# A change to a kernel

A Trainium2 kernel in Tile. Each change is traced through the code before it is run; then its result is given, and at the end why.

## The inputs

From the reference program:

~~~python
kernel_name = 'mk_adj_resnorm_d2_adj_128_c4e846'
def setup_inputs(seed: int = 0):
    np.random.seed(seed)
    _w = jnp.asarray
    def _rec_inputs():
        import jax
        import jax.numpy as jnp
        _gk = jax.random.key(seed)
        x = -0.0003929 + 0.9999 * jax.random.normal(jax.random.fold_in(_gk, 1), (16, 1024, 128), jnp.float32)
        _a = jax.random.bernoulli(jax.random.fold_in(_gk, 2), 0.015625, (1024, 1024))
        _a = jnp.logical_or(_a, jnp.swapaxes(_a, -1, -2))
        _a = jnp.logical_or(_a, jnp.eye(1024, dtype=bool))
        _af = _a.astype(jnp.float32)
        _af = _af * jax.random.uniform(jax.random.fold_in(_gk, 3), (1024, 1024), jnp.float32, 0.05, 0.00012207)
        adj = _af
        return x, adj
    x, adj = _rec_inputs()
    def _L0_gnn_setup():
        import jax, jax.numpy as jnp
        import numpy as np
        key = jax.random.key(seed)
        k1, k2, k3, k4 = jax.random.split(key, 4)
        B, N, F_in, F_out = (16, 8192, 128, 128)
        x = jax.random.normal(k1, (B, N, F_in), dtype=jnp.float32)
        adj = jax.random.uniform(k2, (N, N), dtype=jnp.float32) / N
        stdv = 1.0 / np.sqrt(F_in)
        weight = jax.random.uniform(k3, (F_in, F_out), dtype=jnp.float32, minval=-stdv, maxval=stdv)
        bias = jax.random.uniform(k4, (F_out,), dtype=jnp.float32, minval=-stdv, maxval=stdv)
        return {'x': x, 'adj': adj, 'weight': weight, 'bias': bias}
    _L0_gnn_all = _L0_gnn_setup()
    _L0_gnn_in = {k: v for k, v in _L0_gnn_all.items() if k in ('weight', 'bias', )}
    del _L0_gnn_all
    def _L1_gnn_setup():
        import jax, jax.numpy as jnp
        import numpy as np
        B, N, D = (32, 1024, 128)
        TIME_STEP = 5
        key = jax.random.key(seed)
        ks = jax.random.split(key, 12)
        s2 = 1.0 / np.sqrt(2 * D)
        s1 = 1.0 / np.sqrt(D)
        return {'input': jax.random.normal(ks[0], (B, N, D), jnp.float32), 'in_matrix': jax.random.uniform(ks[1], (N, N), jnp.float32), 'out_matrix': jax.random.uniform(ks[2], (N, N), jnp.float32), 'w3_w': jax.random.normal(ks[3], (D, 2 * D), jnp.float32) * s2, 'w3_b': jnp.zeros((D,), jnp.float32), 'u3_w': jax.random.normal(ks[4], (D, D), jnp.float32) * s1, 'u3_b': jnp.zeros((D,), jnp.float32), 'w4_w': jax.random.normal(ks[5], (D, 2 * D), jnp.float32) * s2, 'w4_b': jnp.zeros((D,), jnp.float32), 'w5_w': jax.random.normal(ks[6], (D, 2 * D), jnp.float32) * s2, 'w5_b': jnp.zeros((D,), jnp.float32), 'u5_w': jax.random.normal(ks[7], (D, D), jnp.float32) * s1, 'u5_b': jnp.zeros((D,), jnp.float32), 'time_step': TIME_STEP}
    _L1_gnn_all = _L1_gnn_setup()
    _L1_gnn_in = {k: v for k, v in _L1_gnn_all.items() if k in ('w3_w', 'w3_b', 'u3_w', 'u3_b', 'w4_w', 'w4_b', 'w5_w', 'w5_b', 'u5_w', 'u5_b', )}
    del _L1_gnn_all
    return {
        "x": x,
        "adj": adj,
        "L0_gnn_weight": _L0_gnn_in["weight"],
        "L0_gnn_bias": _L0_gnn_in["bias"],
        "L1_gnn_w3_w": _L1_gnn_in["w3_w"],
        "L1_gnn_w3_b": _L1_gnn_in["w3_b"],
        "L1_gnn_u3_w": _L1_gnn_in["u3_w"],
        "L1_gnn_u3_b": _L1_gnn_in["u3_b"],
        "L1_gnn_w4_w": _L1_gnn_in["w4_w"],
        "L1_gnn_w4_b": _L1_gnn_in["w4_b"],
        "L1_gnn_w5_w": _L1_gnn_in["w5_w"],
        "L1_gnn_w5_b": _L1_gnn_in["w5_b"],
        "L1_gnn_u5_w": _L1_gnn_in["u5_w"],
        "L1_gnn_u5_b": _L1_gnn_in["u5_b"],
    }
~~~

## The kernel

This version passes the check below.

~~~python
from contextlib import ExitStack
import concourse.bass as bass
import concourse.tile as tile
from concourse import mybir
from concourse.bass import ts
from concourse.masks import make_identity
from concourse._compat import with_exitstack
F32 = mybir.dt.float32
AF = mybir.ActivationFunctionType
ALU = mybir.AluOpType
EPS = 1e-5
STEPS = 5
GROUP = 4
@with_exitstack
def kernel_body(
    ctx: ExitStack,
    tc: tile.TileContext,
    x: bass.AP,
    adj: bass.AP,
    w0: bass.AP,
    b0: bass.AP,
    w3_w: bass.AP,
    w3_b: bass.AP,
    u3_w: bass.AP,
    u3_b: bass.AP,
    w4_w: bass.AP,
    w4_b: bass.AP,
    w5_w: bass.AP,
    w5_b: bass.AP,
    u5_w: bass.AP,
    u5_b: bass.AP,
    out: bass.AP,
):
    nc = tc.nc
    B, N, D = x.shape
    P = 128
    assert D == P and N % P == 0 and B % GROUP == 0
    C = N // P
    HALF = 512
    NH = N // HALF
    CH = HALF // P
    const = ctx.enter_context(tc.tile_pool(name="const", bufs=1))
    ld = ctx.enter_context(tc.tile_pool(name="ld", bufs=3))
    state = ctx.enter_context(tc.tile_pool(name="state", bufs=GROUP + 2))
    work = ctx.enter_context(tc.tile_pool(name="work", bufs=2))
    ps_m = ctx.enter_context(tc.tile_pool(name="ps_m", bufs=2, space=bass.MemoryType.PSUM))
    ps_g = ctx.enter_context(tc.tile_pool(name="ps_g", bufs=4, space=bass.MemoryType.PSUM))
    ps_t = ctx.enter_context(tc.tile_pool(name="ps_t", bufs=2, space=bass.MemoryType.PSUM))
    x_in = {}
    def load_x(b):
        x_in[b] = ld.tile([P, C, D], F32, tag="x", name=f"x_{b}")
        nc.sync.dma_start(x_in[b], x[b].rearrange("(p c) d -> p c d", c=C))
    ident = const.tile([P, P], F32, name="ident")
    make_identity(nc, ident)
    adj_t = const.tile([P, C, N], F32, name="adj_t")
    adj_rows = adj.rearrange("(p c) m -> c p m", c=C)
    for c in range(C):
        raw = ld.tile([P, N], F32, tag="adj", name=f"adj_{c}")
        (nc.sync if c % 2 == 0 else nc.scalar).dma_start(raw, adj_rows[c])
        cols = raw.rearrange("p (q k) -> p k q", k=C)
        for h in range(NH):
            pt = ps_t.tile([P, CH, P], F32, tag="t", name=f"pt_adj_{c}_{h}")
            for k in range(CH):
                nc.tensor.transpose(pt[:, k, :], cols[:, h * CH + k, :], ident)
            dst = adj_t[:, ts(h, CH), ts(c, P)]
            if h % 2 == 0:
                nc.vector.tensor_copy(dst, pt)
            else:
                nc.scalar.copy(dst, pt)
        if c == C // 2:
            load_x(0)
    load_x(1)
    w0_sb = const.tile([P, D], F32, name="w0_sb")
    nc.sync.dma_start(w0_sb, w0)
    b0_bc = const.tile([P, D], F32, name="b0_bc")
    nc.sync.dma_start(b0_bc, bass.AP(tensor=b0.tensor, offset=b0.offset, ap=[[0, P], [1, D]]))
    bias = const.tile([P, 8], F32, name="bias")
    for j, v in enumerate((w3_b, w4_b, w5_b, u3_b, u5_b)):
        nc.scalar.dma_start(bias[:, j : j + 1], v[:, None])
    bz = const.tile([P, 1], F32, name="bz")
    br = const.tile([P, 1], F32, name="br")
    bh = const.tile([P, 1], F32, name="bh")
    nc.vector.tensor_add(bz, bias[:, 0:1], bias[:, 3:4])
    nc.vector.tensor_add(br, bias[:, 1:2], bias[:, 3:4])
    nc.vector.tensor_add(bh, bias[:, 2:3], bias[:, 4:5])
    def gate_weight(w, name):
        cat = w.shape[1] == 2 * D
        rows = work.tile([P, w.shape[1]], F32, tag=f"w{w.shape[1]}", name=f"{name}_rows")
        nc.scalar.dma_start(rows, w)
        if cat:
            both = work.tile([P, D], F32, tag="wsum", name=f"{name}_sum")
            nc.vector.tensor_add(both, rows[:, :D], rows[:, D:])
            rows = both
        pt = ps_t.tile([P, CH, P], F32, tag="t", name=f"pt_{name}")
        nc.tensor.transpose(pt[:, 0, :], rows, ident)
        w_t = const.tile([P, D], F32, name=f"{name}_t")
        nc.vector.tensor_copy(w_t, pt[:, 0, :])
        return w_t
    w3_t = gate_weight(w3_w, "w3")
    w4_t = gate_weight(w4_w, "w4")
    w5_t = gate_weight(w5_w, "w5")
    u3_t = gate_weight(u3_w, "u3")
    u5_t = gate_weight(u5_w, "u5")
    power = const.tile([P, C], F32, name="power")
    nc.vector.memset(power, -0.5)
    rows, res, h_t = {}, {}, {}
    m_t, z_t, rh_t = {}, {}, {}
    def layernorm(y, dst, tag):
        stats = work.tile([P, C, 6], F32, tag="stats", name=f"stats_{tag}")
        mv = work.tile([P, C, 2], F32, tag="mv", name=f"mv_{tag}")
        for c in range(C):
            nc.vector.bn_stats(stats[:, c, :], y[:, c, :])
            nc.vector.bn_aggr(mv[:, c, :], stats[:, c, :])
        rstd = work.tile([P, C], F32, tag="rstd", name=f"rstd_{tag}")
        nc.vector.tensor_scalar(rstd, mv[:, :, 1], EPS, None, ALU.add)
        nc.gpsimd.tensor_tensor(rstd, rstd, power, ALU.pow)
        for c in range(C):
            nc.vector.tensor_scalar(
                dst[:, c, :], y[:, c, :], mv[:, c, 0:1], rstd[:, c : c + 1],
                ALU.subtract, ALU.mult,
            )
    def aggregate(b, s, h):
        src = x_in[b] if s < 0 else rows[b]
        if h == 0:
            m_t[b] = work.tile([P, N], F32, tag="m", name=f"m_{b}_{s}")
        pm = ps_m.tile([P, HALF], F32, tag="m", name=f"pm_{b}_{s}_{h}")
        for c in range(C):
            nc.tensor.matmul(
                pm, src[:, c, :], adj_t[:, c, ts(h, HALF)], start=(c == 0), stop=(c == C - 1)
            )
        nc.scalar.copy(m_t[b][:, ts(h, HALF)], pm)
    def layer0(b):
        xb = x_in.pop(b)
        for c in range(C):
            nc.gpsimd.tensor_add(xb[:, c, :], xb[:, c, :], b0_bc)
        y = work.tile([P, C, D], F32, tag="y", name=f"y0_{b}")
        for h in range(NH):
            pg = ps_g.tile([P, HALF], F32, tag="g", name=f"po_{b}_{h}")
            pg3 = pg.rearrange("p (k d) -> p k d", k=CH)
            for k in range(CH):
                nc.tensor.matmul(
                    pg3[:, k, :], m_t[b][:, ts(h * CH + k, P)], w0_sb, start=True, stop=True
                )
            nc.vector.tensor_add(y[:, ts(h, CH), :], pg3, xb[:, ts(h, CH), :])
        res[b] = state.tile([P, C, D], F32, tag="res", name=f"res_{b}")
        layernorm(y, res[b], f"0_{b}")
        rows[b] = res[b]
    def layer0_transpose(b):
        h_t[b] = state.tile([P, N], F32, tag="h", name=f"h_{b}_in")
        for h in range(NH):
            pt = ps_t.tile([P, CH, P], F32, tag="t", name=f"pt0_{b}_{h}")
            for k in range(CH):
                nc.tensor.transpose(pt[:, k, :], rows[b][:, h * CH + k, :], ident)
            nc.scalar.copy(h_t[b][:, ts(h, HALF)], pt.rearrange("p k q -> p (k q)"))
    def gates(b, s):
        z_t[b] = work.tile([P, N], F32, tag="z", name=f"z_{b}_{s}")
        rh_t[b] = work.tile([P, N], F32, tag="rh", name=f"rh_{b}_{s}")
        u3 = work.tile([P, N], F32, tag="u3", name=f"u3_{b}_{s}")
        for h in range(NH):
            cols = ts(h, HALF)
            pu = ps_g.tile([P, HALF], F32, tag="g", name=f"pu_{b}_{s}_{h}")
            nc.tensor.matmul(pu, u3_t, h_t[b][:, cols], start=True, stop=True)
            nc.scalar.copy(u3[:, cols], pu)
        for w_t, b_t, dst in ((w4_t, br, rh_t[b]), (w3_t, bz, z_t[b])):
            for h in range(NH):
                cols = ts(h, HALF)
                pg = ps_g.tile([P, HALF], F32, tag="g", name=f"pg_{b}_{s}_{h}")
                nc.tensor.matmul(pg, w_t, m_t[b][:, cols], start=True, stop=True)
                nc.vector.tensor_add(dst[:, cols], pg, u3[:, cols])
                nc.scalar.activation(dst[:, cols], dst[:, cols], AF.Sigmoid, bias=b_t)
                if w_t is w4_t:
                    nc.vector.tensor_mul(dst[:, cols], dst[:, cols], h_t[b][:, cols])
    def update(b, s):
        old = h_t[b]
        h_t[b] = state.tile([P, N], F32, tag="h", name=f"h_{b}_{s}")
        hv = work.tile([P, N], F32, tag="hv", name=f"hv_{b}_{s}")
        for h in range(NH):
            cols = ts(h, HALF)
            pg = ps_g.tile([P, HALF], F32, tag="g", name=f"ph_{b}_{s}_{h}")
            nc.tensor.matmul(pg, w5_t, m_t[b][:, cols], start=True, stop=False)
            nc.tensor.matmul(pg, u5_t, rh_t[b][:, cols], start=False, stop=True)
            nc.scalar.activation(hv[:, cols], pg, AF.Tanh, bias=bh)
            nc.vector.tensor_sub(hv[:, cols], hv[:, cols], old[:, cols])
            nc.vector.tensor_mul(hv[:, cols], hv[:, cols], z_t[b][:, cols])
            nc.vector.tensor_add(h_t[b][:, cols], old[:, cols], hv[:, cols])
    def back_to_rows(b, s):
        last = s == STEPS - 1
        if last:
            dst = work.tile([P, C, D], F32, tag="y", name=f"y1_{b}")
        else:
            dst = rows[b] = state.tile([P, C, D], F32, tag="rows", name=f"rows_{b}_{s}")
        for h in range(NH):
            pt = ps_t.tile([P, CH, P], F32, tag="t", name=f"pt_{b}_{s}_{h}")
            for k in range(CH):
                nc.tensor.transpose(pt[:, k, :], h_t[b][:, ts(h * CH + k, P)], ident)
            if last:
                nc.vector.tensor_add(dst[:, ts(h, CH), :], pt, res[b][:, ts(h, CH), :])
            else:
                nc.scalar.copy(dst[:, ts(h, CH), :], pt)
        if last:
            o = work.tile([P, C, D], F32, tag="o", name=f"o_{b}")
            layernorm(dst, o, f"1_{b}")
            nc.gpsimd.dma_start(out[b].rearrange("(p c) d -> p c d", c=C), o)
    units = [
        (g * GROUP + j, s)
        for g in range(B // GROUP)
        for s in range(-1, STEPS)
        for j in range(GROUP)
    ]
    prev = None
    for unit in [*units, None]:
        if unit is not None:
            b, s = unit
            if s < 0 and b + 2 < B:
                load_x(b + 2)
            aggregate(b, s, 0)
        if prev is not None and prev[1] >= 0:
            update(*prev)
        if unit is not None:
            for h in range(1, NH):
                aggregate(b, s, h)
            if s < 0:
                layer0(b)
            else:
                gates(b, s)
        if prev is not None:
            if prev[1] < 0:
                layer0_transpose(prev[0])
            else:
                back_to_rows(*prev)
        prev = unit
_INS = [
    "x", "adj", "L0_gnn_weight", "L0_gnn_bias",
    "L1_gnn_w3_w", "L1_gnn_w3_b", "L1_gnn_u3_w", "L1_gnn_u3_b", "L1_gnn_w4_w", "L1_gnn_w4_b",
    "L1_gnn_w5_w", "L1_gnn_w5_b", "L1_gnn_u5_w", "L1_gnn_u5_b",
]
_OUTS = [((16, 1024, 128), "float32")]
def kernel(**inputs):
    import numpy as _np
    import concourse.bacc as _bacc
    import concourse.tile as _tile
    from concourse import mybir as _mybir
    from concourse.bass_utils import run_bass_kernel_spmd as _run
    nc = _bacc.Bacc("TRN2", target_bir_lowering=False, num_devices=1)
    arrays, args = {}, []
    for name in _INS:
        a = _np.ascontiguousarray(inputs[name])
        arrays[f"in_{name}_dram"] = a
        args.append(nc.dram_tensor(f"in_{name}_dram", a.shape, _mybir.dt.from_np(a.dtype), kind="ExternalInput").ap())
    for i, (shape, dtype) in enumerate(_OUTS):
        dt = _mybir.dt.from_np(_np.dtype(dtype))
        args.append(nc.dram_tensor(f"out_{i}_dram", shape, dt, kind="ExternalOutput").ap())
    with _tile.TileContext(nc) as tc:
        kernel_body(tc, *args)
    r = _run(nc, [arrays], core_ids=[0])
    got = tuple(r.results[0][f"out_{i}_dram"] for i in range(len(_OUTS)))
    return got[0]
~~~

## The check

Each version is built for the chip and then run in the instruction-level simulator with its race detector on. The run must end, and the outputs must be finite and agree with the reference within bounds. A version can fail by a data race, a semaphore race, a deadlock, NaN or inf, wrong values, a read of memory that it has not written, or a refusal by the build. The simulator fills memory that was never written with NaN and refuses most reads of bytes that still belong to an earlier tile. Tile gives a tile its slot at its first write; tiles of one tag take their slots in the order in which the code first writes them, while other ready work may be reordered; a deadlock over slots is found when the kernel is built. The race detector takes semaphore waits and drains, with what follows from them, as order. Queue order serves between TensorE's matmuls and transposes, except in the row-tile case below; on another engine it does not order a compute instruction's write after an earlier compute instruction's read, whatever the distance. It also counts as data races, when nothing orders them, two engines on one PSUM bank and 32-partition quadrant, reads included; two matmuls from different row tiles of one tiling mode into one bank and quadrant; and two Pool instructions in which different Q7 cores both read or both write the same 16 partitions, the cores being counted from each operand's start partition. A wait on an engine's compute instruction covers its earlier compute instructions. Most reads of SBUF or PSUM bytes last written under another tensor's name are refused, padding included.

## Change 1, to the kernel above

~~~diff
--- before.py
+++ after.py
@@ -10,7 +10,7 @@
 ALU = mybir.AluOpType
 EPS = 1e-5
 STEPS = 5
-GROUP = 4
+QUAD = 4
 @with_exitstack
 def kernel_body(
     ctx: ExitStack,
@@ -34,201 +34,357 @@
     nc = tc.nc
     B, N, D = x.shape
     P = 128
-    assert D == P and N % P == 0 and B % GROUP == 0
     C = N // P
-    HALF = 512
-    NH = N // HALF
-    CH = HALF // P
+    HALF = N // 2
+    QT = N // 4
+    CH = C // 2
+    assert D == P and N == 1024 and B % QUAD == 0
+    NQ = B // QUAD
+    PSUM = bass.MemoryType.PSUM
     const = ctx.enter_context(tc.tile_pool(name="const", bufs=1))
-    ld = ctx.enter_context(tc.tile_pool(name="ld", bufs=3))
-    state = ctx.enter_context(tc.tile_pool(name="state", bufs=GROUP + 2))
-    work = ctx.enter_context(tc.tile_pool(name="work", bufs=2))
-    ps_m = ctx.enter_context(tc.tile_pool(name="ps_m", bufs=2, space=bass.MemoryType.PSUM))
-    ps_g = ctx.enter_context(tc.tile_pool(name="ps_g", bufs=4, space=bass.MemoryType.PSUM))
-    ps_t = ctx.enter_context(tc.tile_pool(name="ps_t", bufs=2, space=bass.MemoryType.PSUM))
-    x_in = {}
-    def load_x(b):
-        x_in[b] = ld.tile([P, C, D], F32, tag="x", name=f"x_{b}")
-        nc.sync.dma_start(x_in[b], x[b].rearrange("(p c) d -> p c d", c=C))
+    work = ctx.enter_context(tc.tile_pool(name="work", bufs=1))
+    dram = ctx.enter_context(tc.tile_pool(name="dram", bufs=1, space=bass.MemoryType.DRAM))
+    ps_m = ctx.enter_context(tc.tile_pool(name="ps_m", bufs=1, space=PSUM))
+    ps_g = ctx.enter_context(tc.tile_pool(name="ps_g", bufs=3, space=PSUM))
+    rows = const.tile([P, QUAD, C, D], F32, name="rows")
+    hid = const.tile([P, QUAD, N], F32, name="hid")
+    agg = const.tile([P, QUAD, N], F32, name="agg")
+    tsum = const.tile([P, 4, 2, CH, D], F32, name="tsum")
+    first = const.tile([P, 2, N], F32, name="first")
+    hvs = const.tile([P, 2, HALF], F32, name="hvs")
+    inner = [const.tile([P, 4, 2, 2, D], F32, name=f"inner{i}") for i in range(2)]
+    ypad = [const.tile([P, C, D], F32, name=f"ypad{i}") for i in range(2)]
+    z_of = [tsum[:, i].rearrange("p k c d -> p (k c d)") for i in range(2)]
+    rh_of = [tsum[:, 2 + i].rearrange("p k c d -> p (k c d)") for i in range(2)]
+    saved = dram.tile([B, P, N], F32, name="saved")
+    seeded = [ps_m.tile([P, HALF], F32, name=f"seeded{i}") for i in range(2)]
+    def bank(name):
+        return ps_g.tile([P, HALF], F32, tag="g", name=name)
+    def as_rows(b, src):
+        return src[b].rearrange("(p c) d -> p c d", c=C)
     ident = const.tile([P, P], F32, name="ident")
     make_identity(nc, ident)
-    adj_t = const.tile([P, C, N], F32, name="adj_t")
+    blk = [[const.tile([P, CH, HALF], F32, name=f"a{i}{j}") for j in range(2)] for i in range(2)]
+    s1 = const.tile([P, CH, HALF], F32, name="s1")
+    s2 = const.tile([P, CH, HALF], F32, name="s2")
+    s4 = const.tile([P, CH, HALF], F32, name="s4")
+    outer = {1: blk[0][0], 2: blk[0][1], 3: s4, 4: blk[1][1], 5: s1, 6: s2, 7: blk[1][0]}
+    extra = {
+        n: const.tile([P, 4 if n < 3 else 3, 2, QT], F32, name=f"e{n}") for n in outer
+    }
+    def quarter(n, i, j):
+        return outer[n][:, 2 * j : 2 * j + 2, ts(i, QT)]
+    left = {}
+    for n in outer:
+        e = extra[n]
+        left[n] = {
+            1: quarter(n, 0, 0), 2: quarter(n, 0, 1), 3: e[:, 2], 4: quarter(n, 1, 1),
+            5: e[:, 0], 6: e[:, 1], 7: e[:, 3] if n < 3 else quarter(n, 1, 0),
+        }
+    def inner_left(n, eng):
+        lt = left[n]
+        eng.tensor_add(lt[5], quarter(n, 1, 0), lt[4])
+        eng.tensor_sub(lt[6], lt[5], lt[1])
+        eng.tensor_sub(lt[3], lt[2], lt[6])
+        eng.tensor_sub(lt[7], lt[1], quarter(n, 1, 0))
+    def load(q, dst, src_of):
+        for k in range(QUAD):
+            nc.sync.dma_start(dst[:, k], src_of(q * QUAD + k))
+    def x_rows(b):
+        return as_rows(b, x)
+    def saved_rows(b):
+        return saved[b].rearrange("p (c d) -> p c d", c=C)
     adj_rows = adj.rearrange("(p c) m -> c p m", c=C)
     for c in range(C):
-        raw = ld.tile([P, N], F32, tag="adj", name=f"adj_{c}")
+        raw = agg[:, c % QUAD]
         (nc.sync if c % 2 == 0 else nc.scalar).dma_start(raw, adj_rows[c])
         cols = raw.rearrange("p (q k) -> p k q", k=C)
-        for h in range(NH):
-            pt = ps_t.tile([P, CH, P], F32, tag="t", name=f"pt_adj_{c}_{h}")
+        i, at = divmod(c, CH)
+        for j in range(2):
+            pt = bank(f"pt_adj_{c}_{j}")
+            pt3 = pt.rearrange("p (k q) -> p k q", k=CH)
             for k in range(CH):
-                nc.tensor.transpose(pt[:, k, :], cols[:, h * CH + k, :], ident)
-            dst = adj_t[:, ts(h, CH), ts(c, P)]
-            if h % 2 == 0:
-                nc.vector.tensor_copy(dst, pt)
+                nc.tensor.transpose(pt3[:, k, :], cols[:, j * CH + k, :], ident)
+            dst = blk[i][j][:, :, ts(at, P)]
+            if j == 0:
+                nc.vector.tensor_copy(dst, pt3)
             else:
-                nc.scalar.copy(dst, pt)
-        if c == C // 2:
-            load_x(0)
-    load_x(1)
+                nc.scalar.copy(dst, pt3)
+        if c == CH - 1:
+            load(0, rows, x_rows)
+            inner_left(1, nc.vector)
+            inner_left(2, nc.gpsimd)
+    def outer_left():
+        nc.vector.tensor_add(s1, blk[1][0], blk[1][1])
+        nc.vector.tensor_sub(s2, s1, blk[0][0])
+        nc.vector.tensor_sub(s4, blk[0][1], s2)
+        nc.gpsimd.tensor_sub(blk[1][0], blk[0][0], blk[1][0])
+        inner_left(3, nc.vector)
+        inner_left(6, nc.vector)
+        inner_left(7, nc.gpsimd)
+        inner_left(5, nc.vector)
+        inner_left(4, nc.gpsimd)
     w0_sb = const.tile([P, D], F32, name="w0_sb")
-    nc.sync.dma_start(w0_sb, w0)
+    nc.scalar.dma_start(w0_sb, w0)
     b0_bc = const.tile([P, D], F32, name="b0_bc")
-    nc.sync.dma_start(b0_bc, bass.AP(tensor=b0.tensor, offset=b0.offset, ap=[[0, P], [1, D]]))
+    nc.scalar.dma_start(b0_bc, bass.AP(tensor=b0.tensor, offset=b0.offset, ap=[[0, P], [1, D]]))
     bias = const.tile([P, 8], F32, name="bias")
-    for j, v in enumerate((w3_b, w4_b, w5_b, u3_b, u5_b)):
-        nc.scalar.dma_start(bias[:, j : j + 1], v[:, None])
     bz = const.tile([P, 1], F32, name="bz")
     br = const.tile([P, 1], F32, name="br")
     bh = const.tile([P, 1], F32, name="bh")
-    nc.vector.tensor_add(bz, bias[:, 0:1], bias[:, 3:4])
-    nc.vector.tensor_add(br, bias[:, 1:2], bias[:, 3:4])
-    nc.vector.tensor_add(bh, bias[:, 2:3], bias[:, 4:5])
-    def gate_weight(w, name):
-        cat = w.shape[1] == 2 * D
-        rows = work.tile([P, w.shape[1]], F32, tag=f"w{w.shape[1]}", name=f"{name}_rows")
-        nc.scalar.dma_start(rows, w)
-        if cat:
-            both = work.tile([P, D], F32, tag="wsum", name=f"{name}_sum")
-            nc.vector.tensor_add(both, rows[:, :D], rows[:, D:])
-            rows = both
-        pt = ps_t.tile([P, CH, P], F32, tag="t", name=f"pt_{name}")
-        nc.tensor.transpose(pt[:, 0, :], rows, ident)
-        w_t = const.tile([P, D], F32, name=f"{name}_t")
-        nc.vector.tensor_copy(w_t, pt[:, 0, :])
-        return w_t
-    w3_t = gate_weight(w3_w, "w3")
-    w4_t = gate_weight(w4_w, "w4")
-    w5_t = gate_weight(w5_w, "w5")
-    u3_t = gate_weight(u3_w, "u3")
-    u5_t = gate_weight(u5_w, "u5")
     power = const.tile([P, C], F32, name="power")
     nc.vector.memset(power, -0.5)
-    rows, res, h_t = {}, {}, {}
-    m_t, z_t, rh_t = {}, {}, {}
-    def layernorm(y, dst, tag):
-        stats = work.tile([P, C, 6], F32, tag="stats", name=f"stats_{tag}")
-        mv = work.tile([P, C, 2], F32, tag="mv", name=f"mv_{tag}")
+    w_t = {n: const.tile([P, D], F32, name=f"{n}_t") for n in ("w3", "w4", "w5", "u3", "u5")}
+    def weights():
+        for j, v in enumerate((w3_b, w4_b, w5_b, u3_b, u5_b)):
+            nc.scalar.dma_start(bias[:, j : j + 1], v[:, None])
+        nc.vector.tensor_add(bz, bias[:, 0:1], bias[:, 3:4])
+        nc.vector.tensor_add(br, bias[:, 1:2], bias[:, 3:4])
+        nc.vector.tensor_add(bh, bias[:, 2:3], bias[:, 4:5])
+        for n, (name, w) in enumerate(
+            (("w3", w3_w), ("w4", w4_w), ("w5", w5_w), ("u3", u3_w), ("u5", u5_w))
+        ):
+            raw = ypad[n % 2].rearrange("p c d -> p (c d)")
+            nc.scalar.dma_start(raw[:, : w.shape[1]], w)
+            if w.shape[1] == 2 * D:
+                nc.vector.tensor_add(raw[:, :D], raw[:, :D], raw[:, D : 2 * D])
+            pt = bank(f"pt_{name}")
+            nc.tensor.transpose(pt[:, :P], raw[:, :D], ident)
+            nc.vector.tensor_copy(w_t[name], pt[:, :P])
+        for t in seeded:
+            nc.tensor.matmul(t, w_t["w3"], hid[:, 0, :HALF], start=True, stop=True)
+    def layernorm(y, tag):
+        stats = work.tile([P, C, 6], F32, tag="stats", bufs=2, name=f"stats_{tag}")
+        mv = work.tile([P, C, 2], F32, tag="mv", bufs=2, name=f"mv_{tag}")
         for c in range(C):
             nc.vector.bn_stats(stats[:, c, :], y[:, c, :])
             nc.vector.bn_aggr(mv[:, c, :], stats[:, c, :])
-        rstd = work.tile([P, C], F32, tag="rstd", name=f"rstd_{tag}")
+        rstd = work.tile([P, C], F32, tag="rstd", bufs=2, name=f"rstd_{tag}")
         nc.vector.tensor_scalar(rstd, mv[:, :, 1], EPS, None, ALU.add)
         nc.gpsimd.tensor_tensor(rstd, rstd, power, ALU.pow)
+        shift = work.tile([P, C], F32, tag="shift", bufs=2, name=f"shift_{tag}")
+        nc.vector.scalar_tensor_tensor(shift, mv[:, :, 0], -1.0, rstd, ALU.mult, ALU.mult)
         for c in range(C):
-            nc.vector.tensor_scalar(
-                dst[:, c, :], y[:, c, :], mv[:, c, 0:1], rstd[:, c : c + 1],
-                ALU.subtract, ALU.mult,
+            nc.scalar.activation(
+                y[:, c, :], y[:, c, :], AF.Identity,
+                bias=shift[:, c : c + 1], scale=rstd[:, c : c + 1],
             )
-    def aggregate(b, s, h):
-        src = x_in[b] if s < 0 else rows[b]
-        if h == 0:
-            m_t[b] = work.tile([P, N], F32, tag="m", name=f"m_{b}_{s}")
-        pm = ps_m.tile([P, HALF], F32, tag="m", name=f"pm_{b}_{s}_{h}")
+    def inner_sums(xs, dst, eng):
+        eng.tensor_sub(dst[0], xs(0, 1), xs(0, 0))
+        eng.tensor_sub(dst[1], xs(1, 1), dst[0])
+        eng.tensor_sub(dst[2], xs(1, 1), xs(0, 1))
+        eng.tensor_sub(dst[3], xs(1, 0), dst[1])
+    def blocks_of(src, ns):
+        halves = src.rearrange("p b (h j c) d -> p b h j c d", h=2, j=2)
+        if ns == (1, 2):
+            return lambda j, k: halves[:, k, :, j]
+        if ns == (3,):
+            return lambda j, k: halves[:, 2 + k, 1:2, j]
+        at = {(6, 7): slice(1, 3), (5, 4): slice(0, 4, 3)}[ns]
+        return lambda j, k: tsum[:, at, k, 2 * j : 2 * j + 2]
+    def sums_of(src, ns, eng):
+        t = inner[0 if ns in ((1, 2), (6, 7)) else 1]
+        inner_sums(blocks_of(src, ns), [t[:, i, : len(ns)] for i in range(4)], eng)
+    def outer_sums(src):
+        lo, hi = src[:, 0:2], src[:, 2:4]
+        nc.vector.tensor_sub(tsum[:, 0], hi[:, :, :CH], lo[:, :, :CH])
+        nc.vector.tensor_sub(tsum[:, 1], hi[:, :, CH:], tsum[:, 0])
+        nc.vector.tensor_sub(tsum[:, 2], hi[:, :, CH:], hi[:, :, :CH])
+        nc.vector.tensor_sub(tsum[:, 3], lo[:, :, CH:], tsum[:, 1])
+    def chain(tag, src, ns, results, hooks):
+        xs = blocks_of(src, ns)
+        t = inner[0 if ns in ((1, 2), (6, 7)) else 1]
+        w = len(ns) * QT
+        right = {
+            1: xs(0, 0), 2: xs(1, 0), 3: xs(1, 1), 4: t[:, 3], 5: t[:, 0], 6: t[:, 1], 7: t[:, 2],
+        }
+        def product(a, pm, start):
+            for o, n in enumerate(ns):
+                for c in range(2):
+                    nc.tensor.matmul(
+                        pm[:, ts(o, QT)], right[a][:, o, c, :], left[n][a][:, c, :],
+                        start=(start and o == 0 and c == 0), stop=(c == 1),
+                        skip_group_check=True,
+                    )
+            for hook in hooks.get(a, ()):
+                hook()
+        def acc(name):
+            return ps_m.tile([P, HALF], F32, tag=name, name=f"p{name}_{tag}")
+        def flat(t):
+            return t[:, :w].rearrange("p (o q) -> p o q", o=len(ns))
+        p1, u2, u3 = results(1, 0), results(0, 1), results(1, 1)
+        pa = acc("a")
+        product(1, pa, True)
+        nc.scalar.copy(p1, flat(pa))
+        pb = acc("b")
+        product(6, pb, True)
+        nc.vector.tensor_add(u2, flat(pb), p1)
+        product(2, pa, False)
+        nc.scalar.copy(results(0, 0), flat(pa))
+        product(7, pb, False)
+        nc.vector.tensor_add(u3, flat(pb), p1)
+        pc = acc("c")
+        product(5, pc, True)
+        nc.vector.tensor_add(u3, flat(pc), u3)
+        product(4, pb, False)
+        nc.vector.tensor_add(p1, flat(pb), p1)
+        product(3, pc, False)
+        nc.vector.tensor_add(u2, flat(pc), u2)
+    def aggregate(tag, src, hooks):
+        c11, c21 = agg[:, 0:2, :HALF], agg[:, 0:2, HALF:]
+        c12, c22 = agg[:, 2:4, :HALF], agg[:, 2:4, HALF:]
+        room = src.rearrange("p b c d -> p b (c d)")
+        def two(t):
+            return t.rearrange("p (k n) -> p k n", k=2)
+        def into(t):
+            v = t.rearrange("p o (k i n) -> p o k i n", k=2, i=2)
+            return lambda i, k: v[:, :, k, i]
+        chain(f"12_{tag}", src, (1, 2), into(first), hooks)
+        sums_of(src, (6, 7), nc.vector)
+        nc.vector.tensor_add(c11, two(first[:, 0]), two(first[:, 1]))
+        chain(
+            f"3_{tag}", src, (3,), lambda i, k: agg[:, 2 + k : 3 + k, ts(i, QT)],
+            hooks.get("late", {}),
+        )
+        sums_of(src, (5, 4), nc.gpsimd)
+        p6, p7, p5, p4 = (room[:, k] for k in range(4))
+        chain(f"67_{tag}", src, (6, 7), into(room[:, 0:2]), {})
+        nc.vector.tensor_add(p6, p6, first[:, 0])
+        nc.vector.tensor_add(p7, p7, p6)
+        nc.vector.tensor_add(c12, c12, two(p6))
+        chain(f"54_{tag}", src, (5, 4), into(room[:, 2:4]), {})
+        nc.vector.tensor_add(c21, two(p7), two(p4))
+        nc.vector.tensor_add(c22, two(p7), two(p5))
+        nc.vector.tensor_add(c12, c12, two(p5))
+    def project(q, k, room):
+        b = q * QUAD + k
+        y = room[:, k]
+        nc.sync.dma_start(y, x_rows(b))
+        for h in range(2):
+            po = bank(f"po_{b}_{h}")
+            po3 = po.rearrange("p (k d) -> p k d", k=CH)
+            for c in range(CH):
+                nc.tensor.matmul(
+                    po3[:, c, :], agg[:, k, ts(h * CH + c, P)], w0_sb, start=True, stop=True
+                )
+            nc.vector.tensor_add(y[:, ts(h, CH), :], po3, y[:, ts(h, CH), :])
         for c in range(C):
+            nc.gpsimd.tensor_add(y[:, c, :], y[:, c, :], b0_bc)
+        layernorm(y, f"0_{b}")
+        nc.sync.dma_start(saved_rows(b), y)
+    hid_rows = hid.rearrange("p b (c d) -> p b c d", c=C)
+    rooms = [rows, hid_rows]
+    outer_left()
+    for q in range(NQ):
+        room = rooms[q % 2]
+        if q > 0:
+            load(q, room, x_rows)
+        sums_of(room, (1, 2), nc.vector)
+        sums_of(room, (3,), nc.gpsimd)
+        outer_sums(room)
+        hooks = {}
+        if q > 0:
+            def projection(k, q=q):
+                return lambda: project(q - 1, k, rooms[(q - 1) % 2])
+            hooks = {6: [projection(0)], 2: [projection(1)], 7: [projection(2)], 5: [projection(3)]}
+        aggregate(f"x{q}", room, hooks)
+    weights()
+    for k in range(QUAD):
+        project(NQ - 1, k, rooms[(NQ - 1) % 2])
+    def gates(tag, k):
+        z, rh = z_of[k % 2], rh_of[k % 2]
+        for h in range(2):
+            cols = ts(h, HALF)
+            pu = bank(f"pu_{tag}_{k}_{h}")
+            pz = seeded[h]
             nc.tensor.matmul(
-                pm, src[:, c, :], adj_t[:, c, ts(h, HALF)], start=(c == 0), stop=(c == C - 1)
+                pu, w_t["u3"], hid[:, k, cols], start=True, stop=True, skip_group_check=True
             )
-        nc.scalar.copy(m_t[b][:, ts(h, HALF)], pm)
-    def layer0(b):
-        xb = x_in.pop(b)
-        for c in range(C):
-            nc.gpsimd.tensor_add(xb[:, c, :], xb[:, c, :], b0_bc)
-        y = work.tile([P, C, D], F32, tag="y", name=f"y0_{b}")
-        for h in range(NH):
-            pg = ps_g.tile([P, HALF], F32, tag="g", name=f"po_{b}_{h}")
-            pg3 = pg.rearrange("p (k d) -> p k d", k=CH)
-            for k in range(CH):
-                nc.tensor.matmul(
-                    pg3[:, k, :], m_t[b][:, ts(h * CH + k, P)], w0_sb, start=True, stop=True
-                )
-            nc.vector.tensor_add(y[:, ts(h, CH), :], pg3, xb[:, ts(h, CH), :])
-        res[b] = state.tile([P, C, D], F32, tag="res", name=f"res_{b}")
-        layernorm(y, res[b], f"0_{b}")
-        rows[b] = res[b]
-    def layer0_transpose(b):
-        h_t[b] = state.tile([P, N], F32, tag="h", name=f"h_{b}_in")
-        for h in range(NH):
-            pt = ps_t.tile([P, CH, P], F32, tag="t", name=f"pt0_{b}_{h}")
-            for k in range(CH):
-                nc.tensor.transpose(pt[:, k, :], rows[b][:, h * CH + k, :], ident)
-            nc.scalar.copy(h_t[b][:, ts(h, HALF)], pt.rearrange("p k q -> p (k q)"))
-    def gates(b, s):
-        z_t[b] = work.tile([P, N], F32, tag="z", name=f"z_{b}_{s}")
-        rh_t[b] = work.tile([P, N], F32, tag="rh", name=f"rh_{b}_{s}")
-        u3 = work.tile([P, N], F32, tag="u3", name=f"u3_{b}_{s}")
-        for h in range(NH):
+            nc.scalar.copy(pz, pu)
+            nc.tensor.matmul(
+                pu, w_t["w4"], agg[:, k, cols], start=False, stop=True, skip_group_check=True
+            )
+            nc.scalar.activation(rh[:, cols], pu, AF.Sigmoid, bias=br)
+            nc.vector.tensor_mul(rh[:, cols], rh[:, cols], hid[:, k, cols])
+            nc.tensor.matmul(
+                pz, w_t["w3"], agg[:, k, cols], start=False, stop=True, skip_group_check=True
+            )
+            nc.scalar.activation(z[:, cols], pz, AF.Sigmoid, bias=bz)
+    def update(tag, k):
+        z, rh = z_of[k % 2], rh_of[k % 2]
+        for h in range(2):
             cols = ts(h, HALF)
-            pu = ps_g.tile([P, HALF], F32, tag="g", name=f"pu_{b}_{s}_{h}")
-            nc.tensor.matmul(pu, u3_t, h_t[b][:, cols], start=True, stop=True)
-            nc.scalar.copy(u3[:, cols], pu)
-        for w_t, b_t, dst in ((w4_t, br, rh_t[b]), (w3_t, bz, z_t[b])):
-            for h in range(NH):
-                cols = ts(h, HALF)
-                pg = ps_g.tile([P, HALF], F32, tag="g", name=f"pg_{b}_{s}_{h}")
-                nc.tensor.matmul(pg, w_t, m_t[b][:, cols], start=True, stop=True)
-                nc.vector.tensor_add(dst[:, cols], pg, u3[:, cols])
-                nc.scalar.activation(dst[:, cols], dst[:, cols], AF.Sigmoid, bias=b_t)
-                if w_t is w4_t:
-                    nc.vector.tensor_mul(dst[:, cols], dst[:, cols], h_t[b][:, cols])
-    def update(b, s):
-        old = h_t[b]
-        h_t[b] = state.tile([P, N], F32, tag="h", name=f"h_{b}_{s}")
-        hv = work.tile([P, N], F32, tag="hv", name=f"hv_{b}_{s}")
-        for h in range(NH):
-            cols = ts(h, HALF)
-            pg = ps_g.tile([P, HALF], F32, tag="g", name=f"ph_{b}_{s}_{h}")
-            nc.tensor.matmul(pg, w5_t, m_t[b][:, cols], start=True, stop=False)
-            nc.tensor.matmul(pg, u5_t, rh_t[b][:, cols], start=False, stop=True)
-            nc.scalar.activation(hv[:, cols], pg, AF.Tanh, bias=bh)
-            nc.vector.tensor_sub(hv[:, cols], hv[:, cols], old[:, cols])
-            nc.vector.tensor_mul(hv[:, cols], hv[:, cols], z_t[b][:, cols])
-            nc.vector.tensor_add(h_t[b][:, cols], old[:, cols], hv[:, cols])
-    def back_to_rows(b, s):
-        last = s == STEPS - 1
-        if last:
-            dst = work.tile([P, C, D], F32, tag="y", name=f"y1_{b}")
-        else:
-            dst = rows[b] = state.tile([P, C, D], F32, tag="rows", name=f"rows_{b}_{s}")
-        for h in range(NH):
-            pt = ps_t.tile([P, CH, P], F32, tag="t", name=f"pt_{b}_{s}_{h}")
-            for k in range(CH):
-                nc.tensor.transpose(pt[:, k, :], h_t[b][:, ts(h * CH + k, P)], ident)
-            if last:
-                nc.vector.tensor_add(dst[:, ts(h, CH), :], pt, res[b][:, ts(h, CH), :])
+            ph = bank(f"ph_{tag}_{k}_{h}")
+            nc.tensor.matmul(ph, w_t["w5"], agg[:, k, cols], start=True, stop=False)
+            nc.tensor.matmul(ph, w_t["u5"], rh[:, cols], start=False, stop=True)
+            hv = hvs[:, h]
+            nc.scalar.activation(hv, ph, AF.Tanh, bias=bh)
+            nc.vector.tensor_sub(hv, hv, hid[:, k, cols])
+            nc.vector.tensor_mul(hv, hv, z[:, cols])
+            nc.vector.tensor_add(hid[:, k, cols], hid[:, k, cols], hv)
+    def turn(name, src):
+        pt = bank(name)
+        pt3 = pt.rearrange("p (k q) -> p k q", k=CH)
+        for c in range(CH):
+            nc.tensor.transpose(pt3[:, c, :], src(c), ident)
+        return pt3
+    def back_to_rows(tag, k):
+        for h in range(2):
+            pt = turn(f"pt_{tag}_{k}_{h}", lambda c: hid[:, k, ts(h * CH + c, P)])
+            nc.scalar.copy(rows[:, k, ts(h, CH), :], pt)
+    def to_hidden(q, k):
+        for h in range(2):
+            pt = turn(f"pt0_{q}_{k}_{h}", lambda c: rows[:, k, h * CH + c, :])
+            nc.scalar.copy(hid[:, k, ts(h, HALF)], pt.rearrange("p k q -> p (k q)"))
+    def finish(q, k):
+        b = q * QUAD + k
+        y = ypad[k % 2]
+        nc.sync.dma_start(y, saved_rows(b))
+        for h in range(2):
+            pt = turn(f"pt1_{b}_{h}", lambda c: hid[:, k, ts(h * CH + c, P)])
+            nc.vector.tensor_add(y[:, ts(h, CH), :], pt, y[:, ts(h, CH), :])
+        layernorm(y, f"1_{b}")
+        nc.sync.dma_start(as_rows(b, out), y)
+    def hidden_of(q, k):
+        return lambda: to_hidden(q, k)
+    for q in range(NQ):
+        for s in range(STEPS):
+            tag = f"{q}_{s}"
+            hooks = {}
+            if s == 0:
+                load(q, rows, saved_rows)
+                sums_of(rows, (1, 2), nc.vector)
+                sums_of(rows, (3,), nc.gpsimd)
+                outer_sums(rows)
+                if q > 0:
+                    hooks = {6: [lambda: finish(q - 1, 2)], 5: [lambda: finish(q - 1, 3)]}
+                hooks["late"] = {
+                    a: [hidden_of(q, k)] for a, k in ((1, 0), (2, 1), (5, 2), (3, 3))
+                }
             else:
-                nc.scalar.copy(dst[:, ts(h, CH), :], pt)
-        if last:
-            o = work.tile([P, C, D], F32, tag="o", name=f"o_{b}")
-            layernorm(dst, o, f"1_{b}")
-            nc.gpsimd.dma_start(out[b].rearrange("(p c) d -> p c d", c=C), o)
-    units = [
-        (g * GROUP + j, s)
-        for g in range(B // GROUP)
-        for s in range(-1, STEPS)
-        for j in range(GROUP)
-    ]
-    prev = None
-    for unit in [*units, None]:
-        if unit is not None:
-            b, s = unit
-            if s < 0 and b + 2 < B:
-                load_x(b + 2)
-            aggregate(b, s, 0)
-        if prev is not None and prev[1] >= 0:
-            update(*prev)
-        if unit is not None:
-            for h in range(1, NH):
-                aggregate(b, s, h)
-            if s < 0:
-                layer0(b)
-            else:
-                gates(b, s)
-        if prev is not None:
-            if prev[1] < 0:
-                layer0_transpose(prev[0])
-            else:
-                back_to_rows(*prev)
-        prev = unit
+                def rest(tag=tag):
+                    back_to_rows(tag, 3)
+                    sums_of(rows, (3,), nc.gpsimd)
+                    outer_sums(rows)
+                hooks = {6: [lambda: back_to_rows(tag, 2)], 5: [rest]}
+            aggregate(tag, rows, hooks)
+            last = s == STEPS - 1
+            back = finish if last else back_to_rows
+            at = q if last else f"{q}_{s + 1}"
+            gates(tag, 0)
+            gates(tag, 1)
+            update(tag, 0)
+            gates(tag, 2)
+            update(tag, 1)
+            back(at, 0)
+            gates(tag, 3)
+            update(tag, 2)
+            back(at, 1)
+            if not last:
+                sums_of(rows, (1, 2), nc.gpsimd)
+            update(tag, 3)
+    for k in (2, 3):
+        finish(NQ - 1, k)
 _INS = [
     "x", "adj", "L0_gnn_weight", "L0_gnn_bias",
     "L1_gnn_w3_w", "L1_gnn_w3_b", "L1_gnn_u3_w", "L1_gnn_u3_b", "L1_gnn_w4_w", "L1_gnn_w4_b",
~~~

### Trace

**Step 1. The hunks in order.**
- `GROUP` becomes `QUAD`, with shape constants `QT`=256, `CH`=4, `NQ`=4.
- Pools: `ld` and `state` go. `work` has bufs=1 with per-tile bufs=2. A DRAM pool holds `saved`. `ps_m` has tags seeded0, seeded1, a, b, c; `ps_g` has 3 slots.
- SBUF becomes persistent tiles: `rows`, `hid`, `agg`, `tsum`, `first`, `hvs`, `inner`, `ypad`, four `blk`, `s1/s2/s4`, seven `extra`.
- `adj` is transposed into 2x2 blocks, then `inner_left` and `outer_left` form sums.
- `weights` uses `ypad` as staging and seeds two PSUM banks.
- `layernorm` is in place, by ScalarE Identity with `shift` and `rstd`.
- `chain`/`aggregate` is a two-level seven-product scheme with hooks.
- `gates`, `update`, `turn`, `finish` and the schedule are rewritten.

**Step 2. SBUF bytes per partition.** `rows`, `hid`, `agg`, `tsum`: 4 x 16384 = 65536. `first` 8192, `hvs` 4096, `inner` 16384, `ypad` 8192: 102400. `ident` 512: 102912. `blk` 32768: 135680. `s1,s2,s4` 24576: 160256. `extra` 2 x 8192 + 5 x 6144 = 47104: 207360. `w0_sb`, `b0_bc` 1024: 208384. Five weights 2560: 210944. `bias`, `power`, three scalars 76: 211020. `work`: 384+128+64+64 = 640: 211660. The Trainium skill's SBUF page gives 224 less 16 KiB, 212992. The margin is 1332. Rounding every small tile up to 128 bytes adds 1204, giving 212864, still inside. It fits, though tightly; bytes the builder keeps for itself are not printed.

**Step 3. PSUM banks.** Five tags in `ps_m` at one slot each plus three in `ps_g` make eight banks of 2 KiB. Exactly full.

**Step 4. Are the adjacency blocks right?** `blk[i][j][q, k, at*128+p]` = adj[8p+c, 8q+4j+k], c=4i+at. For c=0, `raw` is `agg[:,0]`; c=4 reuses it after its transposes, a tracked write after read; c=7 fills `blk[1][*]` at=3. `inner_left(1)` and `(2)` run at c=3, when `blk[0][*]` is complete, and write only `extra`, since `lt[7]` is `e[:, 3]` for n<3. So `outer_left` still sees the originals.

**Step 5. In-place left sums.** `s1`=A21+A22, `s2`=s1-A11, `s4`=A12-s2, then `blk[1][0]`=A11-A21. Only afterwards do `inner_left(3,6,7,5,4)` overwrite quarter (1,0) of their own outer tiles, after `lt[5]` has read it. No later outer sum reads those quarters.

**Step 6. Right sums.** `outer_sums` gives T1=B12-B11, T2=B22-T1, T3=B22-B12, T4=B21-T2. `inner_sums` has the same form. `blocks_of` for (1,2) takes batch k and both h; (3,) takes batches 2,3 with h=1; `slice(1,3)` gives T2,T3 for (6,7); `slice(0,4,3)` gives T1,T4 for (5,4). The `ns` order agrees with index `o` each time.

**Step 7. Products in one bank.** Does one `start` serve both column halves? `start=(start and o == 0 and c == 0)`: the first matmul clears the whole bank's bits; o=1, c=0 finds clear bits and overwrites; c=1 adds. The PSUM page of the Trainium skill states exactly this idiom for disjoint columns. `product(2, pa, False)` then adds P2 to P1. `pb` becomes P6, P6+P7, P6+P7+P4; `pc` becomes P5, P5+P3. The results are C11=P1+P2, u3=P1+P6+P7+P5=C22, p1=P1+P6+P7+P4=C21, u2=P1+P6+P5+P3=C12. All four match the algebra, T4's sign included.

**Step 8. Outer combination.** `first[:,0]`, `first[:,1]` hold P1, P2; C11 is their sum. P3 sits in `c12`. `p6`+P1=U2, `p7`+U2=U3, `c12`+U2+P5, `c21`=U3+P4, `c22`=U3+P5. The `two` and `into` views both lay out batch, then 512 rows. Do results in `room` destroy operands? Chains 67 and 54 take their right operands only from `tsum` and `inner`, and chain 3, the last reader of `src`, is traced earlier. `inner[0]` is rewritten by `sums_of(src, (6, 7))` after chain 12, `inner[1]` after chain 3.

**Step 9. First phase hooks.** For q=1, `projection(0..3)` fall at products 6, 2, 7, 5 of chain 12 and read old `agg` before `c11` is written. They write `rooms[0]`, whose P6..P4 were consumed in trip 0. At q=2 `load` refills `rows`, after those projections saved it. The last four projections follow trip 3, in `hid`.

**Step 10. Who writes `seeded` first?** `weights` runs a start matmul over all 512 columns of each bank, reading `hid[:, 0, :HALF]`, which holds trip 3's finite values under that name. The bits stay set, as no other start matmul touches these banks. In `gates`, `nc.scalar.copy(pz, pu)` then a matmul with `start=False` adds onto the copied data; the skill's PSUM page says engine writes leave the bits alone. `pu` carries U3h and then gains W4m. Both gates receive their sum, and biases `br`, `bz` match.

**Step 11. Second phase order.** `z_of`/`rh_of` alias `tsum`. `gates(2)` follows `update(0)`, `gates(3)` follows `update(1)`, and `outer_sums` in `rest` follows `update(3)`. In a middle trip chain 12 needs `rows` 0,1, ready from `back(at,0)`, `back(at,1)`; `back_to_rows(tag,2)` at product 6 and `rest` at 5 precede chain 3. At s=0, `finish(q-1,2/3)` reads `hid` in chain 12, before `to_hidden` writes it at products 1, 2, 5, 3 of chain 3, while `rows` is still intact. The last quad ends with `finish(NQ - 1, k)` for 2 and 3.

**Step 12. Layernorm and operands.** `shift`=-mean*rstd, Identity gives y*rstd+shift; ScalarE takes [P,1] scale and bias. No GpSimd operand is PSUM, each VectorE op has at most one PSUM input, and every operand starts at partition 0.

**Step 13. Slots and DRAM.** Could a hook stall a slot? Every `ps_g` bank is read immediately in trace order, and `pa/pb/pc` readers follow within the chain; no tile waits on something traced later than its replacement. `saved` is a tile, so its write-to-load dependence is tracked.

**Step 14. Weighing.** No fault was found. The riskiest new access is the accumulation onto ScalarE-written `pz`, closed by `nc.tensor.matmul(t, w_t["w3"], hid[:, 0, :HALF], start=True, stop=True)`. Residual doubt lies in the SBUF margin and in fp32 rounding of the two-level scheme, which should stay small. The forecast is a pass.

Verdict before the run: it passes the check (chance of passing: 84 in 100).

### Result

The version passed the check. It also gave the right result on a Trainium2 chip.

## Why change 1 passed

A near version was refused by the build:

~~~text
ValueError: Not enough space for pool "work" with 6.625 kb per partition, max_allocated=0 in MemoryType.SB. There was 5.6875 kb per partition left
  Pool allocated at kernel.py:45
  line 413, in kernel: kernel_body(tc, *args)
~~~

From that version to this one:

~~~diff
--- before.py
+++ after.py
@@ -52,4 +52,5 @@
     tsum = const.tile([P, 4, 2, CH, D], F32, name="tsum")
     first = const.tile([P, 2, N], F32, name="first")
+    hvs = const.tile([P, 2, HALF], F32, name="hvs")
     inner = [const.tile([P, 4, 2, 2, D], F32, name=f"inner{i}") for i in range(2)]
     ypad = [const.tile([P, C, D], F32, name=f"ypad{i}") for i in range(2)]
@@ -210,28 +211,24 @@
         def acc(name):
             return ps_m.tile([P, HALF], F32, tag=name, name=f"p{name}_{tag}")
-        def part(name):
-            return work.tile([P, HALF], F32, tag=name, bufs=1, name=f"{name}_{tag}")
         def flat(t):
             return t[:, :w].rearrange("p (o q) -> p o q", o=len(ns))
+        p1, u2, u3 = results(1, 0), results(0, 1), results(1, 1)
         pa = acc("a")
         product(1, pa, True)
-        p1 = part("p1")
-        nc.scalar.copy(p1[:, :w], pa[:, :w])
+        nc.scalar.copy(p1, flat(pa))
         pb = acc("b")
         product(6, pb, True)
-        u2 = part("u2")
-        nc.vector.tensor_add(u2[:, :w], pb[:, :w], p1[:, :w])
+        nc.vector.tensor_add(u2, flat(pb), p1)
         product(2, pa, False)
         nc.scalar.copy(results(0, 0), flat(pa))
         product(7, pb, False)
-        u3 = part("u3")
-        nc.vector.tensor_add(u3[:, :w], pb[:, :w], p1[:, :w])
+        nc.vector.tensor_add(u3, flat(pb), p1)
         pc = acc("c")
         product(5, pc, True)
-        nc.vector.tensor_add(results(1, 1), flat(pc), flat(u3))
+        nc.vector.tensor_add(u3, flat(pc), u3)
         product(4, pb, False)
-        nc.vector.tensor_add(results(1, 0), flat(pb), flat(p1))
+        nc.vector.tensor_add(p1, flat(pb), p1)
         product(3, pc, False)
-        nc.vector.tensor_add(results(0, 1), flat(pc), flat(u2))
+        nc.vector.tensor_add(u2, flat(pc), u2)
     def aggregate(tag, src, hooks):
         c11, c21 = agg[:, 0:2, :HALF], agg[:, 0:2, HALF:]
@@ -321,5 +318,5 @@
             nc.tensor.matmul(ph, w_t["w5"], agg[:, k, cols], start=True, stop=False)
             nc.tensor.matmul(ph, w_t["u5"], rh[:, cols], start=False, stop=True)
-            hv = first[:, 1, cols]
+            hv = hvs[:, h]
             nc.scalar.activation(hv, ph, AF.Tanh, bias=bh)
             nc.vector.tensor_sub(hv, hv, hid[:, k, cols])
~~~

SBUF space was the place most likely to break. The near version's `part` gave `work` three [P, HALF] F32 tiles of 2048 bytes, 6144 in all. With 640 bytes for `stats`, `mv`, `rstd` and `shift`, that is 6784 bytes, the message's 6.625 kb. Only 5.6875 kb (5824 bytes) was left, so it was 960 short.

The passing version drops `part` and takes `p1, u2, u3 = results(1, 0), results(0, 1), results(1, 1)`, so partial sums live where their results end. It adds `hvs`, 4096 bytes, to `const`. By these numbers 1728 bytes remain for a 640-byte pool, with 1088 spare. The deciding rule is the message's: a pool must fit in what is left. The usable size that these numbers imply is within 244 bytes of the roughly 208 KiB on the skill's SBUF page.

Keeping partials in the destination is sound: `p1` is read by `u2` and `u3` before `nc.vector.tensor_add(p1, flat(pb), p1)` changes it, and chains 67 and 54, which write into `room`, take their right operands only from `tsum` and `inner`.

The other risk is the seed in `pz`. The skill's PSUM page says engine writes leave the bits alone; the start matmuls in `weights` set them, and no later `start=True` touches those banks. The chip run was right.

The trace in hindsight. The forecast was right. Step 2 decided it, and steps 7, 8 and 10 closed the value risks. Recounted, the trace's 211660 bytes against 212992 leave 1332 unpadded. The message implies 1088 spare, 244 fewer; the printed text does not say what takes them. Its padded estimate, 212864, erred on the safe side. The result settles the doubts named in step 14: the SBUF margin and the rounding of the two-level scheme. Steps 1 and 3 took `seeded0` and `seeded1` to be separate tags; the printed code gives them only as names.

To carry over. When a rewrite fills SBUF almost completely, add every pool in bytes, the small work tiles and scratch tiles included. When partial sums move into their destinations, check that each is last read before it is overwritten and that no remaining product reads those bytes as an operand.
